# A change to a kernel

A Trainium2 kernel in raw Bass. Each change is traced through the code before it is run; then its result is given, and at the end why.

## The inputs

The reference program's inputs, by name, type and shape:

~~~text
L0_attn_x: float32 [8, 512, 256]
L0_attn_ln_w: float32 [2, 256]
L0_attn_ln_b: float32 [2, 256]
L0_attn_in_proj_w: float32 [2, 1160, 256]
L0_attn_conv_w: float32 [2, 640, 4]
L0_attn_conv_b: float32 [2, 640]
L0_attn_dt_bias: float32 [2, 8]
L0_attn_A_log: float32 [2, 8]
L0_attn_D: float32 [2, 8]
L0_attn_rms_w: float32 [2, 512]
L0_attn_out_proj_w: float32 [2, 256, 512]
L0_ffn_gate_w: float32 [256, 8]
L0_ffn_gate_b: float32 [8]
L0_ffn_w1: float32 [8, 256, 2048]
L0_ffn_b1: float32 [8, 2048]
L0_ffn_w2: float32 [8, 1024, 256]
L0_ffn_b2: float32 [8, 256]
~~~

## The kernel

This version passes the check below. Parts that the changes do not touch are left out, as marked.

~~~python
from contextlib import ExitStack
import concourse.bass as bass
from concourse import mybir
F32 = mybir.dt.float32
F16 = mybir.dt.float16
I32 = mybir.dt.int32
U32 = mybir.dt.uint32
ALU = mybir.AluOpType
ACT = mybir.ActivationFunctionType
AX = mybir.AxisListType
P = 128
NB, T, D = 8, 512, 256
NK = T // P
KD = D // P
NH, HD, DS = 8, 64, 64
DI = NH * HD
# ... lines 17 to 19 left out
DPROJ = 2 * DI + 2 * DS + NH
OX, OBC, ODT = DI, 2 * DI, 2 * DI + 2 * DS
# ... lines 22 to 56 left out
CONV_ORDER = ["c4", "c0", "c1", "c2", "c3"]
# ... lines 58 to 80 left out
        self.first, self.last, self.s3, self.before = first, last, s3, before
# ... lines 82 to 86 left out
class Chunk:
    def __init__(self, st, k):
# ... lines 89 to 91 left out
        self.kq, self.n = k % 2, NK * self.u + self.k
# ... lines 93 to 118 left out
def build(nc, x, w_in, conv_w, conv_b, ln_w, ln_b, dt_bias, a_log, d_skip, rms_w, w_out,
# ... lines 120 to 124 left out
    step_rows = nc.dram_tensor("step_rows", [2, NK * NH, P], F32, kind="Internal").ap()
    answer = nc.dram_tensor("answer", [NJ * P, D], F32, kind="Internal").ap()
    ctx = ExitStack()
    with ctx:
        def sb(name, shape, dt=F32):
            return ctx.enter_context(nc.sbuf_tensor(name, shape, dt))
        def sem(name):
            return ctx.enter_context(nc.semaphore(name))
# ... lines 133 to 158 left out
        def carver():
            at = [0]
            def carve(*shape, dt=F32, peek=False):
                n = 1
                for s in shape:
# ... lines 164 to 172 left out
                if len(shape) == 2:
                    ap = ap.rearrange("p (a b) -> p a b", a=shape[0])
                elif len(shape) == 3:
                    ap = ap.rearrange("p (a b c) -> p a b c", a=shape[0], b=shape[1])
                elif len(shape) == 4:
                    ap = ap.rearrange("p (a b c d) -> p a b c d", a=shape[0], b=shape[1], c=shape[2])
# ... lines 179 to 185 left out
        acc = carve(2, T)
# ... lines 187 to 191 left out
        dtb, aneg, dsk = carve(2, NH), carve(2, NH), carve(2, NH)
# ... lines 193 to 195 left out
        bT, cT = carve(2, T), carve(2, T)
        zs = carve(2, NK, DI)
        step_t, step_b = carve(2, P), carve(NK, NH * P)
        xs, dtx, xw, xd = carve(2, NH, HD), carve(2, NH, HD), carve(2, NH, HD), carve(2, NH, HD)
        decay, mix = carve(NH, P), carve(2, NH, P)
        bs = carve(2, NK, DS)
        ex = carve(2, 3, NK * NH)
        wdt = carve(2, NK, NH)
        wout_raw = [carve(NCT, D, peek=True)]
        y1, y2 = carve(2, NH, HD), carve(2, NH, HD)
        state, state_d = carve(2, NH, HD), carve(NH, HD)
# ... lines 207 to 214 left out
        dtr, nab, e1, l1 = carve(NK, NH), carve(NK, NH), carve(NK, NH), carve(NK, NH)
        dt_s, a_s = carve(2, NK, NH), carve(2, NK, NH)
# ... lines 217 to 223 left out
        g = carve(2, NH, HD)
# ... lines 225 to 265 left out
        py = ctx.enter_context(nc.psum_tensor("py", [P, T], F32))
        pz = ctx.enter_context(nc.psum_tensor("pz", [P, T], F32))
        CBT, IDENT4 = pe_[0][:, 0:P], pe_[1]
        def routing_temps(bank, first):
            def at(off, *shape):
                n = 1
                for s in shape:
                    n *= s
                ap = bank[:, first + off:first + off + n]
                return ap.rearrange("p (a b) -> p a b", a=shape[0]) if len(shape) == 2 else ap
# ... lines 276 to 278 left out
        LATE_LG, LATE_RK = py[:, 0:NK * NE], pz[:, 0:2 * NK * NE]
        CS, STEP, BTR = pm[:, 0:3 * NK * NH], pm[0:NK * NH, P:2 * P], pm[:, 0:NK * DS]
# ... lines 281 to 313 left out
        y_full, y_free = sem("y_full"), sem("y_free")
        z_full, z_free = sem("z_full"), sem("z_free")
        s_ready = sem("s_ready")
        sd_ready = sem("sd_ready")
        ysum_ready = sem("ysum_ready")
        g_ready = sem("g_ready")
# ... lines 320 to 341 left out
        w_raw_in = sem("w_raw_in")
        w_have = sem("w_have")
        bias_in = sem("bias_in")
        xh_ready, x_done = sem("xh_ready"), sem("x_done")
        high0 = sem("high0")
        bias_ready = sem("bias_ready")
        glu_done = [sem("glu_done0"), sem("glu_done1")]
        hi_done = [sem("hi_done0"), sem("hi_done1")]
        uf_ready, ul_ready = sem("uf_ready"), sem("ul_ready")
        gh_ready = sem("gh_ready")
        late_w = sem("late_w")
        xq_in = [sem(f"xq_in{i}") for i in range(WB)]
        f_t_full, f_t_free = sem("f_t_full"), sem("f_t_free")
        f_full = [sem(f"f_full{i}") for i in range(4)]
        silu_done = [sem("silu_done0"), sem("silu_done1")]
        act_done = sem("act_done")
        o_full, o_ready = sem("o_full"), sem("o_ready")
        ans_out = [sem(f"ans_out{i}") for i in range(WB)]
        c_plan = sem("c_plan")
        need_ready = sem("need_ready")
        x1_back = sem("x1_back")
        f_sum = sem("f_sum")
        got = [sem(f"got{b}") for b in range(NB)]
        f_var, f_rs, f_out = sem("f_var"), sem("f_rs"), sem("f_out")
        w_half, w_ready, b_ready = sem("w_half"), sem("w_ready"), sem("b_ready")
        f_scale = sem("f_scale")
        cleared = sem("cleared")
        slots_ready = sem("slots_ready")
        low_got = sem("low_got")
        out_done = sem("out_done")
        c_fin = sem("c_fin")
        N_PARAMS = 8
        N_CONSTS = 1
# ... lines 375 to 382 stand in the diff
            def turned(v):
                if v == 0:
                    return 1, 1
                return 0, 1 + 6 * v if v <= 10 else 69 + 8 * (v - 11)
            def load_hln(w):
                q = w % 2
                if w >= 2:
                    bank, fills = turned(w - 2)
                    sp.wait_ge(a_full[bank], fills)
                if w < NB:
                    sp.dma_start(hln[:, q], rows(x, w)).then_inc(hln_in[q], 16)
                else:
                    b = min(w - NB, NB - 1)
                    sp.wait_ge(stored[b % 2], 16 * (b // 2 + 1) + 16)
                    sp.dma_start(hln[:, q], rows(h1, b)).then_inc(hln_in[q], 16)
            load_hln(0)
            n_params = [0]
            def param(dst, src):
                sp.dma_start(dst, src).then_inc(params, 16)
                n_params[0] += 1
            for n, src in enumerate((ln_w, ln_b)):
                sp.dma_start(ln_two[:, n], src).then_inc(ln_in, 16)
            param(dtb, dt_bias.unsqueeze(0).to_broadcast([P, 2, NH]))
            param(aneg, a_log.unsqueeze(0).to_broadcast([P, 2, NH]))
            param(dsk, d_skip.unsqueeze(0).to_broadcast([P, 2, NH]))
            param(cw, conv_w)
            param(cb, conv_b)
            param(rmsw, rms_w)
            param(gw, gate_w.rearrange("(k p) e -> p k e", p=P))
            param(gb, gate_b.unsqueeze(0).to_broadcast([P, NE]))
            assert n_params[0] == N_PARAMS
            load_hln(1)
            for l in range(2):
# ... lines 416 to 422 left out
            def store_steps(v):
                sp.wait_ge(ex_ready, v + 1)
                sp.dma_start(step_rows[v % 2], step_t[0:NK * NH, v % 2]).then_inc(step_out, 16)
                sp.wait_ge(step_out, 16 * (v + 1))
            def spread_steps(v, k):
                if v > 0:
                    sp.wait_ge(scan_done, 2 * (NK * (v - 1) + k + 1))
                sp.dma_start(step_b[:, k], step_rows[v % 2, k * NH:(k + 1) * NH].rearrange("h t -> (h t)").unsqueeze(0)
                             .to_broadcast([P, NH * P])).then_inc(step_in[k], 16)
# ... lines 432 to 436 left out
            for u in range(MAMBA_UNITS + 1):
# ... lines 438 to 452 left out
                if 2 <= u < 2 + CLEAR_STEPS:
                    a, b = NTILE + (u - 2) * CLEAR, NTILE + (u - 1) * CLEAR
                    sp.dma_start(answer[a * P:b * P, :].rearrange("(j p) d -> p j d", p=P),
                                 zeros[:, 0:D].unsqueeze(1).to_broadcast([P, CLEAR, D])).then_inc(cleared, 16)
                if u == MAMBA_UNITS:
# ... lines 458 to 465 left out
                    sp.dma_start(b2a, b2.unsqueeze(0).to_broadcast([P, NE, D])).then_inc(bias_in, 16)
# ... lines 467 to 513 left out
        def _(pe):
# ... lines 515 to 518 left out
            def s1_fill(st, name):
                l, vq = st.next_layer, 1 - st.q
# ... lines 521 to 531 left out
                elif name == "dt":
# ... lines 533 to 537 left out
                    def go(bank):
                        for k in range(NK):
                            for n, (d, (a, b)) in enumerate(passes):
                                ins = pe.matmul(bank[:, k * NH:(k + 1) * NH], uT[:, vq, a, d, k * P:(k + 1) * P],
                                                win[:, l, b, d, ODT:ODT + NH], start=(n == 0), stop=(n == len(passes) - 1))
                        return ins
                elif name[0] == "c":
                    c = int(name[1])
                    def go(bank):
                        for n, (d, (a, b)) in enumerate(passes):
                            ins = pe.matmul(bank[:, :], win[:, l, b, d, OX + c * P:OX + (c + 1) * P], uT[:, vq, a, d, :],
                                            start=(n == 0), stop=(n == len(passes) - 1))
                        return ins
                else:
                    k = int(name[1])
                    def go(bank):
                        for n, (d, (a, b)) in enumerate(passes):
                            ins = pe.matmul(bank[:, :], uT[:, vq, a, d, k * P:(k + 1) * P], win[:, l, b, d, 0:DI],
# ... lines 556 to 615 left out
                    else:
                        s1_fill(st, n)
            def chunk_a(c):
                q, k = c.q, c.k
                tk = slice(k * P, (k + 1) * P)
                if k == 0:
                    pe.wait_ge(xc_done, 5 * c.u + 5)
                at_least(pe, pt_free, c.use("a"))
                for t in range(NCT):
                    ins = pe.transpose(pt[:, t * P:(t + 1) * P], xcT[:, q, t, tk], ident[:, :])
                ins.then_inc(pt_full, 1)
            def chunk_cb(c):
                q, n, k = c.q, c.n, c.k
                tk = slice(k * P, (k + 1) * P)
                if k == 0:
                    pe.wait_ge(xc_done, 5 * c.u + 1)
                at_least(pe, m_done, n)
                if c.st.s3 and k == 0:
                    pe.wait_ge(slot_ready, c.st.u - NB)
                pe.matmul(CBT, bT[0:DS, q, tk], cT[0:DS, q, tk], start=True, stop=True).then_inc(cb_full, 1)
            def steps(v, vq):
                pe.wait_ge(a_ready, v + 1)
                at_least(pe, out_free, NK * (v - 1))
                for s, w in enumerate((tri_le, tri_gt, ones)):
                    pe.matmul(CS[:, s * NK * NH:(s + 1) * NK * NH], w[:, :], a_s[:, vq].rearrange("p k h -> p (k h)"),
                              start=True, stop=True)
                pe.transpose(STEP, a_s[:, vq].rearrange("p k h -> p (k h)"), ident[:, :]).then_inc(cs_full, 1)
            def turn_b(v, vq, outs):
                pe.wait_ge(xc_done, 5 * v + 1)
                pe.wait_ge(ex_ready, v + 1)
                at_least(pe, out_free, outs)
                pe.sem_inc(hop, 1)
                for k in range(NK):
                    ins = pe.transpose(BTR[:, k * DS:(k + 1) * DS], bT[0:DS, vq, k * P:(k + 1) * P], ident[0:DS, 0:DS])
# ... lines 650 to 657 stand in the diff
                pe.wait_ge(m_done, n + 1)
                pe.wait_ge(dtx_ready, n + 1)
                at_least(pe, y_free, n)
                if c.st.first and c.k == 0:
                    pe.wait_ge(gate_ready, 1)
                for h in range(NH):
                    ins = pe.matmul(py[:, h * HD:(h + 1) * HD], mix[:, kq, h, :], dtx[:, kq, h, :], start=True, stop=True)
                ins.then_inc(y_full, 1)
            def chunk_s(c):
                q, k, kq = c.q, c.k, c.kq
# ... lines 668 to 675 stand in the diff
                gk = g[:, c.kq].rearrange("p h d -> p (h d)")
                for t in range(NCT):
                    ins = pe.transpose(pt[:, t * P:(t + 1) * P], gk[:, t * P:(t + 1) * P], ident[:, :])
                ins.then_inc(pt_full, 1)
            def chunk_d(c):
                pe.wait_ge(pt_free, c.use("o") + 1)
                at_least(pe, out_free, c.n)
                if c.st.first and c.k == 0:
                    pe.wait_ge(prepared, 2)
                if not c.st.last:
                    if c.k == 0:
                        pe.wait_ge(ex_ready, c.u + 2)
                    elif c.k == 1:
                        pe.wait_ge(bs_ready, c.u + 2)
                elif c.k == 0:
                    pe.wait_ge(bs_ready, c.u + 1)
                passes = [(t, ab) for t in range(NCT) for ab in PASSES]
                for n, (t, (a, b)) in enumerate(passes):
                    ins = pe.matmul(OUT, gT[:, c.kq, a, t, :], wout[:, c.layer, b, t, :],
                                    start=(n == 0), stop=(n == len(passes) - 1))
                ins.then_inc(out_full, 1)
            def prologue(st):
                do_fills(st, ["ln0"])
                do_fills(st, ["ln1"])
                do_fills(st, ["dt"])
                do_fills(st, ["c4"])
                do_fills(st, ["c0"])
                steps(0, 0)
                do_fills(st, ["c1"])
                turn_b(0, 0, 0)
                do_fills(st, ["c2"])
                gate_sums()
                chunk_cb(Chunk(st, NK))
# ... lines 709 to 981 left out
            result(NGRP, 1, ex_[1] % 2)
        @block.scalar
        def _(act_e):
            e = act_e
            def wait_fill(st, name):
                bank, before = st.fill(name)
                e.wait_ge(a_full[bank], before + 1)
                return bank, before
            def ln_out(st, name):
                bank, _ = wait_fill(st, name)
                d, ahead = int(name[2]), not (st.u == -1 and len(name) == 3) if isinstance(st.u, int) else True
                w, wq = (st.u + 2, st.q) if ahead else (0, 0)
                if not ahead and d == 0:
                    e.wait_ge(ln_wide, 1)
                e.sem_inc(hop, 1)
                for dst in (uT[:, wq, 0, d, :], uf[:, d, :]):
                    ins = e.activation(dst, pa[bank][:, :], ACT.Identity,
                                       scale=lnw[:, bass.ds(w, 1), d], bias=lnb[:, bass.ds(w, 1), d])
                ins.then_inc(a_free[bank], 1)
            def conv_first(st, c):
                idx = CONV_ORDER.index(c)
                l, m, mq = st.next_layer, 5 * (st.u + 1) + idx, (1 - st.q + idx) % 2
                bank, _ = wait_fill(st, c)
                at_least(e, xc_done, m - 1)
                ct = int(c[1])
                e.activation(acc[:, mq], pa[bank][:, :], ACT.Identity, scale=cw[:, l, ct, TAPS - 1:TAPS],
                             bias=cb[:, l, ct:ct + 1]).then_inc(acc_init, 1)
            def conv_silu(st, c):
                idx, ct, vq = CONV_ORDER.index(c), int(c[1]), 1 - st.q
                mq = (1 - st.q + idx) % 2
                bank, before = st.fill(c)
                e.wait_ge(a_free[bank], before + 1)
                if ct < NCT:
# ... lines 1015 to 1021 stand in the diff
                e.activation(zs[:, 1 - st.q, k, :], pa[bank][:, :], ACT.Silu, scale=1.0 / S1).then_inc(a_free[bank], 1)
            def softplus(st):
                v = st.u + 1
                e.preload_act_table_set("natural_log_exp_and_others")
                e.wait_ge(sp_in, v + 1)
                e.activation(e1, nab, ACT.Exp).then_inc(c_act, 1)
                e.wait_ge(c_act, v + 1)
                e.activation(l1, e1, ACT.Ln, bias=1.0).then_inc(sp_ln, 1)
            def steps(st):
                v, vq = st.u + 1, 1 - st.q
                e.wait_ge(cs_full, v + 1)
                at_least(e, step_out, 16 * (v - 1))
                e.activation(step_t[0:NK * NH, vq, 1:P], STEP[:, 1:P], ACT.Exp)
                e.activation(ex[:, vq].rearrange("p s n -> p (s n)"), CS, ACT.Exp).then_inc(ex_ready, 1)
            def b_rows(st):
                e.wait_ge(btr_full, st.u + 2)
                e.activation(bs[:, 1 - st.q].rearrange("p k n -> p (k n)"), BTR, ACT.Copy).then_inc(bs_ready, 1)
            def chunk_a(c):
                n, kq = c.n, c.kq
                e.wait_ge(pt_full, c.use("a") + 1)
                at_least(e, xd_ready, n - 1)
                e.activation(xs[:, kq].rearrange("p h d -> p (h d)"), pt[:, :], ACT.Copy).then_inc(pt_free, 1)
            def chunk_c(c):
                kq = c.kq
                e.wait_ge(pt_full, c.use("o") + 1)
                e.activation(gT[:, kq, 0].rearrange("p c t -> p (c t)"), pt[:, :], ACT.Copy, scale=SG).then_inc(gh_ready, 1)
            def squares(c):
                q, n, kq = c.q, c.n, c.kq
                e.wait_ge(g_ready, n + 1)
                at_least(e, ss_ready, n)
                e.activation(junk, g[:, kq].rearrange("p h d -> p (h d)"), ACT.Square, scale=DI ** -0.5,
                             accum_out=ss[:, q, c.k:c.k + 1]).then_inc(ss_ready, 1)
            def chunk_d(c):
# ... lines 1055 to 1057 left out
                e.activation(ob[:, c.q, c.k, :], OUT, ACT.Copy, scale=1.0 / S2).then_inc(out_free, 1)
            def end_scale(st):
                wq = 1 - st.q
                e.wait_ge(srs_ready, st.u)
                e.wait_ge(out_free, NK * st.u)
                e.sem_inc(hop, 1)
                for k in range(NK):
                    ins = e.activation(ob[:, wq, k, :], ob[:, wq, k, :], ACT.Copy, scale=srs[:, k:k + 1])
                ins.then_inc(h_scaled, 1)
            def h_out(st, half):
                bank, _ = wait_fill(st, f"t{half}")
                e.activation(hT[:, 2 * half:2 * half + 2].rearrange("p k d t -> p (k d t)"), pa[bank][:, :],
                             ACT.Copy).then_inc(a_free[bank], 1)
            def root_out(q, first, end_):
                e.wait_ge(ss_ready, NK * (MAMBA_UNITS - 1) + end_)
                e.activation(ssd[:, first:end_], ss[:, q, first:end_], ACT.Sqrt, bias=eps[:, 0:1]).then_inc(e_root, 1)
            def root_x1(st):
                e.wait_ge(r_var, st.u - NB)
                e.activation(rsd, rve, ACT.Sqrt).then_inc(e_root, 1)
            def ln_apply(w, wq):
                e.wait_ge(ln_rs, w + 1)
                for k in range(NK):
                    ins = e.activation(hln[:, wq, k, :], hln[:, wq, k, :], ACT.Identity, scale=rs[:, k:k + 1],
                                       bias=nb[:, k:k + 1])
                ins.then_inc(ln_done, 1)
            def x1_apply(st):
                wq = 1 - st.q
                e.wait_ge(r_rs, st.u - NB)
                before = st.h - 1 if wq == 1 else st.h
                e.wait_ge(stored[wq], 16 * before + 16)
                e.wait_ge(scattered[wq], 128 * (before - 4) + 16)
                e.sem_inc(hop, 1)
                for k in range(NK):
                    ins = e.activation(x1b[:, wq, k, 0:D], ob[:, wq, k, :], ACT.Identity, scale=rrs[:, k:k + 1],
                                       bias=rnb[:, k:k + 1])
# ... lines 1093 to 1099 stand in the diff
            def high_parts(n):
                if n == 0:
                    e.wait_ge(w_raw_in, 64)
                for a, b, scale in quarter(n):
                    ins = e.activation(w_split[:, 0, 0, a:b], w_raw[:, a:b], ACT.Copy, scale=scale)
                ins.then_inc(high0, 1)
            def prologue(st):
                ln_out(st, "ln0")
                ln_out(st, "ln1")
                rates()
                softplus(st)
                conv_first(st, "c4")
                steps(st)
                conv_first(st, "c0")
                conv_silu(st, "c4")
                conv_first(st, "c1")
                conv_silu(st, "c0")
                conv_first(st, "c2")
                conv_silu(st, "c1")
                conv_first(st, "c3")
                conv_silu(st, "c2")
                z_silu(st, 0)
                high_out(0)
                ln_apply(1, 1)
                z_silu(st, 1)
                conv_silu(st, "c3")
                z_silu(st, 2)
                chunk_a(Chunk(st, NK))
                ln_out(st, "ln0n")
                ln_out(st, "ln1n")
                b_rows(st)
                z_silu(st, 3)
            def first(st):
# ... lines 1133 to 1282 left out
            def epilogue(st):
# ... lines 1284 to 1291 left out
                e.activation(b1v, b1a[:, :, 0:NF], ACT.Copy, scale=S1).then_inc(bias_ready, 1)
                x1_apply(st)
                gap_tanh(st)
            def rows_out(i, r):
                e.wait_ge(f_t_full, WB * i + (r + 1))
                e.activation(xh[:, r % WB].rearrange("p d t -> p (d t)"), pt[:, 0:KD * P], ACT.Copy).then_inc(xh_ready, 1)
            def high_in(l, k):
                e.activation(win[:, l, 0, k], win_raw[:, l, k], ACT.Copy, scale=S1).then_inc(win_hi, 1)
            def high_out(l):
                e.wait_ge(wout_scaled, l + 1)
                e.activation(wout[:, l, 0], wout_raw[l], ACT.Copy).then_inc(wout_hi, 1)
# ... lines 1303 to 1317 left out
            def gate(i, r, half, ex_):
# ... lines 1319 to 1322 left out
                for f in range(4):
                    ff = NF + 4 * half + f
                    ins = e.activation(sg[:, half, f, :], GATE[half][:, f * P:(f + 1) * P], ACT.Silu,
                                       bias=b1a[:, bass.ds(ex_, 1), ff], scale=1.0 / S1)
                ins.then_inc(silu_done[half], 1)
            def high_part(i, r, half):
                e.wait_ge(glu_done[half], WB * i + (r + 1))
                e.activation(acth[:, r, 4 * half:4 * half + 4].rearrange("p f t -> p (f t)"), GLU[half][:, :],
                             ACT.Copy).then_inc(hi_done[half], 1)
            def tile(i, r, ex_):
# ... lines 1333 to 1339 left out
                e.activation(b_row[:, r], b2a[:, bass.ds(ex_, 1), :].rearrange("p o d -> p (o d)"), ACT.Copy,
# ... lines 1341 to 1345 left out
            e.activation(b2a, b2a, ACT.Copy, scale=S1 * S2).then_inc(bias_ready, 1)
# ... lines 1347 to 1352 left out
            e.activation(b_row[:, 0], b2a[:, bass.ds(first, 1), :].rearrange("p o d -> p (o d)"), ACT.Copy,
# ... lines 1354 to 1379 left out
        def _(dve):
# ... lines 1381 to 1398 left out
            def g_low(c):
                dve.wait_ge(gh_ready, c.n + 1)
                dve.scalar_tensor_tensor(gT[:, c.kq, 1].rearrange("p c t -> p (c t)"), pt[:, :], SG,
                                         gT[:, c.kq, 0].rearrange("p c t -> p (c t)"), ALU.mult,
                                         ALU.subtract).then_inc(pt_free, 1)
            def dt_first(st):
                l, v = st.next_layer, st.u + 1
                bank, _ = wait_fill(st, "dt")
                src = pa[bank][:, 0:NK * NH].rearrange("p (k h) -> p k h", k=NK)
                ins = dve.scalar_tensor_tensor(dtr, src, 1.0 / S1, dtb[:, l].unsqueeze(1).to_broadcast([P, NK, NH]),
# ... lines 1409 to 1412 left out
            def dt_last(st, ch):
                l, v, vq = st.next_layer, st.u + 1, 1 - st.q
                dve.wait_ge(sp_ln, v + 1)
                ch.link(dve.scalar_tensor_tensor(dt_s[:, vq], dtr, 0.0, l1, ALU.max, ALU.add))
                dve.tensor_tensor(a_s[:, vq], dt_s[:, vq], aneg[:, l].unsqueeze(1).to_broadcast([P, NK, NH]),
                                  ALU.mult).then_inc(a_ready, 1)
            def taps(st, c, ch):
                idx, ct, l = CONV_ORDER.index(c), int(c[1]), st.next_layer
                m, mq = 5 * (st.u + 1) + idx, (1 - st.q + idx) % 2
                bank, _ = st.fill(c)
                dve.wait_ge(acc_init, m + 1)
                for s in range(1, TAPS):
                    ins = dve.scalar_tensor_tensor(acc[:, mq, s:T], pa[bank][:, 0:T - s],
                                                   cw[:, l, ct, TAPS - 1 - s:TAPS - s], acc[:, mq, s:T],
# ... lines 1427 to 1444 left out
            def weigh(st):
                v, vq = st.u + 1, 1 - st.q
                dve.wait_ge(ex_ready, v + 1)
                dve.wait_ge(a_ready, v + 1)
                dve.tensor_tensor(wdt[:, vq].rearrange("p k h -> p (k h)"), ex[:, vq, 1],
                                  dt_s[:, vq].rearrange("p k h -> p (k h)"), ALU.mult).then_inc(wdt_ready, 1)
            def scan(c):
                dve.wait_ge(step_in[c.k], 16 * (c.u + 1))
                flat = decay.rearrange("p h t -> p (h t)")
                for h in range(2):
                    at_least(dve, m_done, c.n)
                    dve.tensor_tensor_scan(flat[:, h * T:(h + 1) * T], step_b[:, c.k, h * T:(h + 1) * T], IDENT4[:, :],
                                           0.0, ALU.mult, ALU.add).then_inc(scan_done, 1)
            def chunk_mix(c):
                n, kq = c.n, c.kq
                dve.wait_ge(scan_done, 2 * n + 2)
                dve.wait_ge(cb_full, n + 1)
                at_least(dve, y_full, n - 1)
                dve.tensor_tensor(mix[:, kq], decay, CBT.unsqueeze(1).to_broadcast([P, NH, P]),
                                  ALU.mult).then_inc(m_done, 1)
            def chunk_b1(c):
                if c.k > 0:
                    dve.wait_ge(z_full, c.u6 + 2 * c.k)
                    dve.tensor_tensor(y1[:, c.kq], pz.rearrange("p (h d) -> p h d", h=NH), over_p(ex[:, c.q, 0, c.k * NH:(c.k + 1) * NH]),
                                      ALU.mult).then_inc(z_free, 1)
            def chunk_b2(c):
                n, k, kq = c.n, c.k, c.kq
                dve.wait_ge(y_full, n + 1)
                at_least(dve, g_ready, n - 1)
                if k > 0:
                    dve.wait_ge(ysum_ready, 3 * c.u + k)
                    other = y1
                else:
                    dve.wait_ge(xd_ready, n + 1)
                    other = xd
                dve.tensor_tensor(y2[:, kq], py.rearrange("p (h d) -> p h d", h=NH), other[:, kq],
                                  ALU.add).then_inc(y_free, 1)
            def next_state(c):
# ... lines 1483 to 1490 stand in the diff
                dve.wait_ge(srs_ready, MAMBA_UNITS - 1 + n)
            def end_last(st, k):
                wq = 1 - st.q
                dve.wait_ge(hres_in[wq], 16 * st.h)
                dve.wait_ge(out_free, NK * (MAMBA_UNITS - 1) + k + 1)
                ins = dve.scalar_tensor_tensor(ob[:, wq, k, :], ob[:, wq, k, :], srs[:, k:k + 1],
                                               hres[:, wq, k, :], ALU.mult, ALU.add)
                if k % 2 == 1:
                    ins.then_inc(h_last, 1)
            def stats_last(st, half):
                dve.wait_ge(h_last, half + 1)
                for k in (2 * half, 2 * half + 1):
                    ins = dve.bn_stats(rst6[:, k, :], ob[:, 1 - st.q, k, :])
                return ins
            def moments(st, ch, ins):
                ch.link(ins)
                dve.sem_inc(hop, 1)
                for k in range(NK):
                    ins = dve.bn_aggr(rmv[:, k, :], rst6[:, k, :])
                ch.link(ins)
                at_least(dve, r_rs, st.u - NB - 1)
                dve.tensor_scalar(rnm, rmv[:, :, 0], -1.0, None, ALU.mult)
                dve.tensor_scalar(rve, rmv[:, :, 1], EPS, None, ALU.add).then_inc(r_var, 1)
            def root_rows(st):
                dve.wait_ge(e_root, 3)
                dve.reciprocal(rrs, rsd).then_inc(r_pow, 1)
                dve.wait_ge(r_pow, st.u - NB)
                dve.tensor_tensor(rnb, rnm, rrs, ALU.mult).then_inc(r_rs, 1)
            def s3_stats(st):
                ch = Chain(dve, c_dve3, 12, st.u - (NB + 1))
                wq = 1 - st.q
                dve.wait_ge(h_ready, st.u)
                for k in range(NK):
# ... lines 1524 to 1526 left out
            def s3_top(st, ch):
# ... lines 1528 to 1551 left out
                iota = iota_e[:, :].unsqueeze(1).to_broadcast([P, NK, NE])
                for s in range(2):
                    ins = dve.tensor_tensor(oh[:, s], iota, TOP_F[:, :, s].unsqueeze(2).to_broadcast([P, NK, NE]),
# ... lines 1555 to 1836 left out
            def cells(ap, n=NJT):
                return ap.unsqueeze(2).to_broadcast([1, n, NE])
# ... lines 1839 to 1844 left out
            def count_tiles():
# ... lines 1846 to 1848 left out
                step(dve.tensor_tensor(tcmp, cnt.unsqueeze(2).to_broadcast([P, NE, NTILE]),
                                       j128.unsqueeze(1).to_broadcast([P, NE, NTILE]), ALU.is_gt))
# ... lines 1851 to 1859 left out
            def places():
                step(dve.tensor_tensor(cmp_, jrow[:, :].unsqueeze(2).to_broadcast([P, NJT, NE]),
                                       end.unsqueeze(1).to_broadcast([P, NJT, NE]), ALU.is_ge))
# ... lines 1863 to 1870 left out
            def starts_of_tiles():
                step(dve.tensor_tensor(cmp_nt[0:1], cmp_[0:1], nt_p[0:1].unsqueeze(1).to_broadcast([1, NJT, NE]), ALU.mult))
                dve.tensor_reduce(stj[0:1], cmp_nt[0:1], AX.X, ALU.add)
            def parities():
                step(dve.tensor_tensor(cmp_[0:1], cmp_[0:1], sign[0:1, :].unsqueeze(1).to_broadcast([1, NJT, NE]), ALU.mult))
# ... lines 1876 to 1891 left out
            def plan_out():
                step(dve.tensor_tensor(usedj[0:1, 0:NJ], jrow[0:1, 0:NJ], end[0:1, NE - 2:NE - 1].to_broadcast([1, NJ]),
# ... lines 1894 to 1907 left out
            def rows_of_pick(s):
                step(dve.tensor_tensor(behind, route[:, :, s].unsqueeze(2).to_broadcast([P, NTILE, NE - 1]),
                                       qbase[:, 1:NE].unsqueeze(1).to_broadcast([P, NTILE, NE - 1]), ALU.is_ge))
                step(dve.tensor_tensor(behind, behind, moved.unsqueeze(1).to_broadcast([P, NTILE, NE - 1]), ALU.mult))
# ... lines 1912 to 1918 left out
            def tiles_needed():
# ... lines 1920 to 1922 left out
                step(dve.tensor_tensor(cmp7[0:1], n7[0:1].unsqueeze(2).to_broadcast([1, NB, NTILE]),
                                       j128[0:1].unsqueeze(1).to_broadcast([1, NB, NTILE]), ALU.is_gt))
                step(dve.tensor_reduce(t7[0:1], cmp7[0:1], AX.X, ALU.add))
                step(dve.tensor_scalar(t7[0:1], t7[0:1], end[0:1, NE - 2:NE - 1], None, ALU.add))
            def turns_needed():
                step(dve.tensor_tensor(cmpj[0:1], jrow[0:1, 0:NJ].unsqueeze(1).to_broadcast([1, NB, NJ]),
                                       t7[0:1].unsqueeze(2).to_broadcast([1, NB, NJ]), ALU.is_lt))
# ... lines 1930 to 2034 left out
                dve.wait_ge(c_fin, fin_steps[0])
            def spread_of(b):
                if b == 0:
                    dve.wait_ge(x1_back, 16 * NB)
                dve.wait_ge(got[b], 16 * LG)
                rows_b = total[:, b * LG:(b + 1) * LG, :]
                dve.tensor_tensor(rows_b, rows_b, high[:, b * LG:(b + 1) * LG, :], ALU.add).then_inc(f_sum, 1)
                dve.wait_ge(f_sum, b + 1)
                for k in range(LG):
                    ins = dve.bn_stats(fst[:, b, k], total[:, b * LG + k])
                fin_step(ins)
                for k in range(LG):
                    ins = dve.bn_aggr(fmv[:, b, k], fst[:, b, k])
                fin_step(ins)
                dve.tensor_scalar(fve[:, b], fmv[:, b, :, 1], EPS, None, ALU.add).then_inc(f_var, 1)
            def scale_of(b):
                dve.wait_ge(f_rs, b + 1)
                fin_step(dve.reciprocal(frs[:, b], fsd[:, b]))
                dve.scalar_tensor_tensor(fnb[:, b], fmv[:, b, :, 0], -1.0, frs[:, b], ALU.mult, ALU.mult
                                         ).then_inc(f_scale, 1)
            spread_of(0)
            for b in range(1, NB):
                spread_of(b)
                scale_of(b - 1)
            scale_of(NB - 1)
        @block.gpsimd
        def _(pool):
            own = [0]
            def next_(ins):
                own[0] += 1
                ins.then_inc(c_pool, 1)
                pool.wait_ge(c_pool, own[0])
            next_(pool.memset(zeros[:, :], 0.0))
            for s in range(2):
# ... lines 2069 to 2074 stand in the diff
            pool.iota(sign_i[:, :], [[0, NE // 2], [-2, 2]], base=1, channel_multiplier=0)
            pool.iota(jrow_i[:, :], [[1, NJT]], base=0, channel_multiplier=0)
            next_(pool.iota(jdum_i[:, :], [[0, NJT // WB], [P, WB]], base=DUMMY, channel_multiplier=0))
            pool.tensor_copy(sign[:, :], sign_i[:, :])
            pool.tensor_copy(jrow[:, :], jrow_i[:, :])
            next_(pool.tensor_copy(jdum[:, :], jdum_i[:, :]))
            pool.tensor_copy(iota_e[:, :], jrow[:, 0:NE])
            pool.tensor_scalar(qbase[:, :], jrow[:, 0:NE], float(QROWS), 0.0, ALU.mult, ALU.add)
            pool.tensor_scalar(count[:, :], jrow[:, 0:NE], float(QROWS), 0.0, ALU.mult, ALU.add)
            pool.tensor_scalar(later[:, :], jrow[:, 0:NE], -1.0, float(NE - 1), ALU.mult, ALU.add)
            pool.affine_select(out=tri_le[:, :], in_=ones[:, :], compare_op=ALU.is_ge, fill=0.0, base=0,
                               pattern=[[1, P]], channel_multiplier=-1)
            pool.affine_select(out=tri_lt[:, :], in_=ones[:, :], compare_op=ALU.is_gt, fill=0.0, base=0,
                               pattern=[[1, P]], channel_multiplier=-1)
            pool.affine_select(out=tri_gt[:, :], in_=ones[:, :], compare_op=ALU.is_gt, fill=0.0, base=0,
                               pattern=[[-1, P]], channel_multiplier=1)
            next_(pool.affine_select(out=ident[:, :], in_=ones[:, :], compare_op=ALU.is_equal, fill=0.0, base=0,
# ... lines 2092 to 2098 stand in the diff
                    if n > 0 and e > 0:
                        pool.wait_ge(w_raw_in, 16 * (4 * e + n))
                    a, b = n * WEX // 4, (n + 1) * WEX // 4
                    pool.dma_start(w_raw[:, a:b], w_exp[bass.ds(expert, 1), :, a:b].rearrange("o p n -> (o p) n")
                                   ).then_inc(w_raw_in, 16)
            def first_weights():
                for s in range(2):
                    pool.wait_ge(a_free[s], LAST_HB)
                pool.wait_ge(lead_ready, 1)
                load_weights(0)
            def split(e):
                p = e % 2
                for n in range(4):
                    for a, b, scale in quarter(n):
                        raw, high, low = w_raw[:, a:b], w_split[:, p, 0, a:b], w_split[:, p, 1, a:b]
                        pool.tensor_scalar(high, raw, scale, 0.0, ALU.mult, ALU.add)
                        next_(pool.tensor_scalar(raw, raw, scale, 0.0, ALU.mult, ALU.add))
                        ins = pool.tensor_tensor(low, raw, high, ALU.subtract)
                next_(ins)
                pool.sem_inc(w_have, 1)
            def link(ins, done, before):
                ins.then_inc(done, 1)
                pool.wait_ge(done, before + 1)
            def u_low(w, wq, st, name):
                (bank, before), d = st.fill(name), int(name[2])
                pool.wait_ge(a_free[bank], before + 1)
                pool.tensor_tensor(uT[:, wq, 1, d, :], uf[:, d, :], uT[:, wq, 0, d, :], ALU.subtract
                                   ).then_inc(ul_ready, 1)
            def rsqrt_ln(w):
                pool.wait_ge(ln_var, w + 1)
                at_least(pool, ln_done, w)
                link(pool.tensor_tensor(rs, ve, half_neg[:, :], ALU.pow), ln_pow, w)
                pool.tensor_tensor(nb, nm, rs, ALU.mult).then_inc(ln_rs, 1)
# ... lines 2132 to 2140 left out
            def rsqrt_x1(st):
                pool.wait_ge(r_var, st.u - NB)
                at_least(pool, x1_ready, st.u - (NB + 1))
                link(pool.tensor_tensor(rrs, rve, half_neg[:, :], ALU.pow), r_pow, st.u - (NB + 1))
                pool.tensor_tensor(rnb, rnm, rrs, ALU.mult).then_inc(r_rs, 1)
            def scatter(m, mq, first, end_):
                if first == 0:
                    pool.wait_ge(slot_ready, m + 1)
                    pool.wait_ge(x1_ready, m + 1)
                    pool.sem_inc(hop, 1)
                late = isinstance(m, int) and m >= BEFORE_LEAD
                for n in range(first, end_):
                    pool.indirect_dma_start(queue, bass.IndirectOffsetOnAxis(ap=slot[:, mq, n:n + 1], axis=0),
                                            x1b[:, mq, n % NK, :], None
                                            ).then_inc(late_rows if late else scattered[mq], 16)
            def scatter_before(st, first, end_):
                if st.s3 and not (isinstance(st.u, int) and st.u == NB + 1):
                    scatter(st.u - NB - 2, st.q, first, end_)
            def x_dt(c):
                q, n, k, kq = c.q, c.n, c.k, c.kq
                pool.wait_ge(pt_free, c.use("a") + 1)
                at_least(pool, y_full, n - 1)
                pool.tensor_tensor(dtx[:, kq], xs[:, kq], by_head(dt_s[:, q, k]), ALU.mult).then_inc(dtx_ready, 1)
            def x_w(c):
                q, k, kq, u6 = c.q, c.k, c.kq, c.u6
                pool.wait_ge(pt_free, c.use("a") + 1)
                pool.wait_ge(wdt_ready, c.u + 1)
                at_least(pool, z_full, (u6 + 1) if k == 2 else (u6 - 1 - 2 * k))
                pool.tensor_tensor(xw[:, kq], xs[:, kq], by_head(wdt[:, q, k]), ALU.mult).then_inc(xw_ready, 1)
            def x_d(c):
                n, kq = c.n, c.kq
                at_least(pool, y_free, n - 1)
                pool.tensor_tensor(xd[:, kq], xs[:, kq], by_head(dsk[:, c.layer]), ALU.mult).then_inc(xd_ready, 1)
# ... lines 2174 to 2180 stand in the diff
                pool.wait_ge(xd_ready, c.n + 1)
                pool.tensor_tensor(y1[:, c.kq], y1[:, c.kq], xd[:, c.kq], ALU.add).then_inc(ysum_ready, 1)
            def gated(c):
                n, k, kq = c.n, c.k, c.kq
                pool.wait_ge(y_free, n + 1)
                at_least(pool, ss_ready, n - 1)
                before = {0: -1, 1: 1, 2: 3, 3: 5}[k]
                if isinstance(c.u, int) and c.u == 0 and k < 2:
                    before = 0
                at_least(pool, pt_free, 8 * c.u + before if before or k >= 2 else 0)
                pool.tensor_tensor(g[:, kq], y2[:, kq], zs[:, c.q, k].rearrange("p (h d) -> p h d", h=NH),
                                   ALU.mult).then_inc(g_ready, 1)
            def prologue(st):
                u_low(0, 0, st, "ln0")
                u_low(0, 0, st, "ln1")
                scale_out()
                rsqrt_ln(1)
                x_w(Chunk(st, NK))
                u_low(1, 1, st, "ln0n")
                u_low(1, 1, st, "ln1n")
                x_dt(Chunk(st, NK))
                x_d(Chunk(st, NK))
            def first(st):
                c = [Chunk(st, k) for k in range(NK + 1)]
                gated(c[0])
                x_dt(c[1])
                x_w(c[1])
                scatter_before(st, 0, 1)
                scatter_before(st, 1, 2)
                x_d(c[1])
                x_dt(c[2])
                x_w(c[2])
                add_xd(c[1])
                scatter_before(st, 2, 3)
                rsqrt_ln(st.u + 2)
# ... lines 2216 to 2334 left out
            def widen():
                pool.wait_ge(ln_in, 32)
                for n, dst in enumerate((lnw, lnb)):
                    for l, first, end_ in ((0, 0, NB), (1, NB, 2 * NB + 1)):
                        ins = pool.tensor_copy(dst[:, first:end_], ln_two[:, n, l:l + 1].to_broadcast([P, end_ - first, KD]))
# ... lines 2340 to 2390 left out
def kernel(**inputs):
# ... lines 2392 to 2397 left out
    def columns(a, tiles):
        a = a.reshape((a.shape[0], tiles, P) + a.shape[2:])
# ... lines 2400 to 2422 left out
    for name, a in laid.items():
        a = _np.ascontiguousarray(a)
        arrays[f"in_{name}"] = a
        args.append(nc.dram_tensor(f"in_{name}", a.shape, _mybir.dt.from_np(a.dtype), kind="ExternalInput").ap())
# ... lines 2427 to 2430 left out
~~~

## The check

Each version is built for the chip and then run in the instruction-level simulator with its race detector on. The run must end, and the outputs must be finite and agree with the reference within bounds. A version can fail by a data race, a semaphore race, a deadlock, NaN or inf, wrong values, a read of memory that it has not written, or a refusal by the build. The simulator fills memory that was never written with NaN and refuses most reads of bytes that still belong to an earlier tile.

## Change 1, to the kernel above

~~~diff
--- before.py
+++ after.py
@@ -375,8 +375,9 @@
         GATE, VALUE, GLU = [pe_[0], pe_[1]], [pa[0], pa[1]], [pm, pz]
         def rows(dram, b):
             return dram[b].rearrange("(k p) d -> p k d", p=P)
+        HALVES = ((slice(0, DS), slice(0, NH // 2)), (slice(DS, P), slice(NH // 2, NH)))
         def over_p(ap, k=None):
-            return ap.unsqueeze(2).to_broadcast([ap.shape[0], NH, HD])
+            return ap.unsqueeze(2).to_broadcast([ap.shape[0], ap.shape[1], HD])
         block = ctx.enter_context(nc.Block())
         @block.sync
         def _(sp):
@@ -650,8 +651,8 @@
                 ins.then_inc(btr_full, 1)
             def chunk_z(c):
                 pe.wait_ge(z_free, c.u6 + 2 * c.k - 1)
-                pe.matmul(pz[:, :], cT[0:DS, c.q, c.k * P:(c.k + 1) * P],
-                          state[0:DS, (c.k - 1) % 2].rearrange("p h d -> p (h d)"),
+                pe.matmul(pz[:, :], cT[:, c.q, c.k * P:(c.k + 1) * P],
+                          state[:, (c.k - 1) % 2].rearrange("p h d -> p (h d)"),
                           start=True, stop=True).then_inc(z_full, 1)
             def chunk_y(c):
                 n, kq = c.n, c.kq
@@ -668,8 +669,10 @@
                 pe.wait_ge(xw_ready, 3 * c.u + k + 1)
                 at_least(pe, z_free, c.u6 + 2 * k)
                 pe.wait_ge(bs_ready, c.u + 1)
-                pe.matmul(pz[0:DS, :], bs[:, q, k, :], xw[:, kq].rearrange("p h d -> p (h d)"),
-                          start=True, stop=True).then_inc(z_full, 1)
+                for rows_, heads in HALVES:
+                    ins = pe.matmul(pz[rows_, heads.start * HD:heads.stop * HD], bs[:, q, k, :],
+                                    xw[:, kq, heads].rearrange("p h d -> p (h d)"), start=True, stop=True)
+                ins.then_inc(z_full, 1)
             def chunk_c(c):
                 pe.wait_ge(g_ready, c.n + 1)
                 pe.wait_ge(pt_free, c.use("o"))
@@ -1015,7 +1018,8 @@
                     ins = e.activation(xcT[:, vq, ct, :], acc[:, mq], ACT.Silu)
                 else:
                     e.activation(bT[0:DS, vq], acc[0:DS, mq], ACT.Silu)
-                    ins = e.activation(cT[0:DS, vq], acc[DS:P, mq], ACT.Silu)
+                    e.activation(cT[0:DS, vq], acc[DS:P, mq], ACT.Silu)
+                    ins = e.activation(cT[DS:P, vq], acc[DS:P, mq], ACT.Silu)
                 ins.then_inc(xc_done, 1)
             def z_silu(st, k):
                 bank, _ = wait_fill(st, f"z{k}")
@@ -1093,7 +1097,10 @@
                 ins.then_inc(x1_ready, 1)
             def first_state(c):
                 e.wait_ge(z_full, c.u6 + 1)
-                e.activation(state[0:DS, 0].rearrange("p h d -> p (h d)"), pz[0:DS, :], ACT.Copy).then_inc(z_free, 1)
+                for rows_, heads in HALVES:
+                    ins = e.activation(state[rows_, 0, heads].rearrange("p h d -> p (h d)"),
+                                       pz[rows_, heads.start * HD:heads.stop * HD], ACT.Copy)
+                ins.then_inc(z_free, 1)
             def gap_tanh(st):
                 e.wait_ge(gap_ready, st.u - NB)
                 e.activation(p2, gap, ACT.Tanh, scale=0.5).then_inc(p2_ready, 1)
@@ -1483,8 +1490,10 @@
                 k, kq = c.k, c.kq
                 dve.wait_ge(z_full, c.u6 + 2 * k + 1)
                 dve.wait_ge(sd_ready, 2 * c.u + k)
-                dve.tensor_tensor(state[0:DS, kq], pz[0:DS].rearrange("p (h d) -> p h d", h=NH), state_d[0:DS],
-                                  ALU.add).then_inc(z_free, 1)
+                for rows_, heads in HALVES:
+                    ins = dve.tensor_tensor(state[rows_, kq, heads], pz[rows_].rearrange("p (h d) -> p h d", h=NH)[:, heads],
+                                            state_d[rows_, heads], ALU.add)
+                ins.then_inc(z_free, 1)
             def roots(first, end_, n):
                 dve.wait_ge(e_root, n)
                 dve.reciprocal(srs[:, first:end_], ssd[:, first:end_]).then_inc(srs_ready, 1)
@@ -2069,6 +2078,7 @@
                 row = DUMMY + s * P
                 pool.dma_start(queue[row:row + P, :], zeros[:, :]).then_inc(scattered[s], 16)
             pool.memset(step_t[0:NK * NH, :, 0:1], 0.0)
+            pool.memset(state.rearrange("p a h d -> p (a h d)"), 0.0)
             next_(pool.memset(ones[:, :], 1.0))
             pool.memset(half_neg[:, :], -0.5)
             pool.memset(eps[:, :], EPS)
@@ -2092,7 +2102,7 @@
                                      pattern=[[-1, P]], channel_multiplier=1))
             pool.sem_inc(consts, 1)
             def by_head(ap):
-                return ap.unsqueeze(2).to_broadcast([ap.shape[0], NH, HD])
+                return ap.unsqueeze(2).to_broadcast([ap.shape[0], ap.shape[1], HD])
             def load_weights(e):
                 expert = pool.value_load(at_pos[0:1, e:e + 1], min_val=0, max_val=NE - 1)
                 for n in range(4):
@@ -2174,7 +2184,7 @@
             def old_state(c):
                 q, k, u6 = c.q, c.k, c.u6
                 pool.wait_ge(z_free, u6 + 2 * k - 1)
-                pool.tensor_tensor(state_d[0:DS], state[0:DS, (k - 1) % 2], by_head(ex[0:DS, q, 2, k * NH:(k + 1) * NH]),
+                pool.tensor_tensor(state_d, state[:, (k - 1) % 2], by_head(ex[:, q, 2, k * NH:(k + 1) * NH]),
                                    ALU.mult).then_inc(sd_ready, 1)
             def add_xd(c):
                 pool.wait_ge(z_free, c.u6 + 2 * c.k)
~~~

### Trace

1. Hunks in order.
 - `HALVES` is new: partitions 0:64 with heads 0:4, and 64:128 with heads 4:8. `over_p` broadcasts by `ap.shape[1]` instead of `NH`.
 - `chunk_z`: both operands grow from 64 to 128 partitions (`cT`, `state`), into `pz`.
 - `chunk_s`: one matmul into `pz[0:DS, :]` becomes two, into `pz[0:64, 0:256]` and `pz[64:128, 256:512]`, with one `z_full`.
 - `conv_silu` for c4: a third ACTIVATE writes `cT[DS:P, vq]`; `xc_done` moves to it.
 - `first_state` and `next_state`: two half instructions each, with one `z_free`.
 - Pool start: new `memset` of all of `state`.
 - `by_head` uses `ap.shape[1]`; `old_state` runs on 128 partitions of `state_d`, `state` and `ex`.

2. Helper shapes. `over_p` is seen on `ex[:, c.q, 0, k*NH:(k+1)*NH]`, which is [128, 8]. `by_head` is seen on `dt_s[:, q, k]`, `wdt[:, q, k]`, `dsk[:, c.layer]` and the `ex` slice, all [128, 8]. Each broadcast is still [128, 8, 64], so printed callers are unchanged.

3. The arithmetic. After `chunk_s`, rows 0:64 hold `bs.T @ xw` for heads 0-3 and rows 64:128 the same 64 state rows for heads 4-7. `chunk_z` computes, for head h, the sum over 128 rows of `cT[p,t] * state[p,h]`. For h = 1, rows 64:128 must be zero; for h = 5, rows 0:64 must be zero and `cT[64:128]` must equal `cT[0:64]`.
 The two ACTIVATEs from `acc[DS:P, mq]` give identical copies. So the result equals the old one provided the off blocks are zero and finite.

4. Who writes the off blocks of `state`? `pool.memset(state.rearrange("p a h d -> p (a h d)"), 0.0)` clears both slots on 128 partitions. `carve(2, NH, HD)` yields a contiguous 3-D view, so the regrouping is legal. The later printed writers are `first_state` on `state[rows_, 0, heads]` and `next_state` on `state[rows_, kq, heads]`, diagonal blocks only. For k = 0, 1, 2 the slots are 0, 1, 0; the next unit starts again at slot 0. The off blocks stay zero through the last unit.

5. Is that memset ordered before its readers and later writers? It has no increment, but `next_(pool.memset(ones...))` follows, and so do Pool's `xw_ready` increments. The Trainium skill's GPSIMD page has each Q7 core go through instructions in order, and completion requires all eight cores, so a later Pool completion implies the memset's.
 The page's warning concerns a Pool reader of another core's partitions. `old_state` reads the same partitions it owns, and long after a semaphore wait.
 The chain for the first unit is: `x_w` increments `xw_ready`; `chunk_s` waits on `xw_ready`; `z_full` rises; `first_state` waits `c.u6 + 1`; `z_free` rises; `chunk_z` at k = 1 waits `u6 + 1`. DVE's first write follows `z_full` as well. The order is closed.

6. Could the memset destroy early-loaded data through an overlay? `wout_raw = [carve(NCT, D, peek=True)]` stands just before `y1`. With `NCT` = DI/P = 4, it is 4 x 256 x 4 = 4096 bytes per partition, and `y1` alone is 2 x 8 x 64 x 4 = 4096 bytes. The view ends where `y2` begins, so `state` is not under it. The carving of `win_raw` and `wout_raw[1]` is left out, so nothing further is read into it. No printed line places early data on `state`.

7. Upper `cT`. `chunk_z` now reads `cT[64:128]`. It is written before `xc_done`, which now sits on the last of three ACTIVATEs; ACT is a strict FIFO per the skill's PSUM page, so the increment covers the earlier two. `chunk_cb` at k = 0 waits `5 * c.u + 1`, which is c4's increment as c4 is first in `CONV_ORDER`. `chunk_z` comes later on PE.
 For reuse of the slot, the lower half already had `chunk_z` as a reader in the same instruction, so whatever holds back a rewrite of `cT[0:DS]` against it holds back the third ACTIVATE, which is later on the same queue.
 `acc` is released to `conv_first` by `xc_done`, which now includes the extra read. The new ACTIVATE keeps partitions 64:128 on both sides, so it is legal.

8. `chunk_s` operands. The stationary `bs[:, q, k, :]` is 128 x 64 and the moving `xw[:, kq, heads]` is 128 x 256. The second output starts at partition 64, a legal column tile position. Each output stays in one bank (256 fp32 columns).
 Does the second `start=True` clear the first result? The zero region is the bank times the quadrants written: 0-1 for the first, 2-3 for the second. They are disjoint, each group is one matmul, and only bits are cleared, never data.
 Do the two collide? Both use all 128 rows, so there is one row tile; different column tiles may write one bank. Matmuls complete in program order, so `z_full` on the second covers the first.

9. Are the unwritten corners of `pz` read? `first_state` reads `pz[rows_, heads.start * HD:heads.stop * HD]`, that is 0:256 on the low rows and 256:512 on the high rows. `next_state` takes `pz[rows_]` viewed [64, 8, 64] and sliced by `heads`: the same bytes. `chunk_b1` reads the whole bank, but only after `chunk_z` wrote all 128 x 512. No unwritten byte is read.

10. Semaphore counts for a unit: `z_full` goes s0, z1, s1, z2, s2, z3 = 6, as before, since each split pair increments once. `first_state` waits u6+1; `chunk_b1` at k = 1 waits u6+2; `next_state` at k = 1 waits u6+3; `chunk_b1` at k = 3 waits u6+6. `z_free` likewise is one per reader. No count shifts and no wait was removed, so no hang appears.

11. `old_state`. `ex[:, q, 2, ...]` on partitions 64:128 comes from `CS = pm[:, 0:3*NK*NH]`, written by matmuls with a 128-column stationary (`ones`), and ACT's Exp covers all 128. `state` is fully defined, so `state_d` is finite everywhere. No PSUM operand is used on Pool.
 Reuse of `state_d`: at k = 2 Pool waits `z_free` u6+3+... = u6+2*2-1 = u6+3, which is `next_state` at k = 1, incremented after its second half; VectorE is FIFO. Reuse of `state`: `next_state` at k = 2 writes slot 0, last read by `old_state` at k = 1 and `chunk_z` at k = 1, both behind its waits on `sd_ready` and `z_full`. Next unit's `first_state` waits for s0, after z3 in PE order, so z3 has finished reading slot 0.

12. `next_state` halves: one PSUM input, one SBUF input and an SBUF output, all starting at partition 64 in the second. The two-SBUF-input quadrant hang cannot arise. The two halves touch disjoint bytes, so no wait between them is needed; the same holds for `first_state`.

13. Weighing. The riskiest new access is `chunk_z`'s read of the off-diagonal blocks of `state`; it is closed by the whole-tile `pool.memset(state...)` together with the `xw_ready`, `z_full`, `z_free` chain. Next is the matmul at PSUM partition 64, legal by the column tile rule. The leftover doubt is in unseen overlays and the builder's handling of that fp32 column tile. The forecast is a pass.

Verdict before the run: it passes the check (chance of passing: 88 in 100).

### Result

The version passed the check. It also gave the right result on a Trainium2 chip.

## Why change 1 passed

A near version failed with a data race:

~~~text
RaceCondition: Serialization hazard (Pool instruction with Q7 core 4 reading SBUF partitions 64-79 then Pool instruction with Q7 core 0 reading SBUF partitions 64-79): the earlier instruction is Pool instruction #61 and engine Pool is only synchronized with Pool instructions through #59 when the current instruction issues; two Q7 cores both reading, or both writing, the same 16 SBUF partitions at the same time can corrupt data and hang the Pool engine (seen on trn2 hardware). Make the Pool engine wait for the earlier instruction's completion before it issues the current one.
Earlier instruction:
[cut]
~~~

From that version to this one:

~~~diff
--- before.py
+++ after.py
@@ -2185,8 +2185,6 @@
                 q, k, u6 = c.q, c.k, c.u6
                 pool.wait_ge(z_free, u6 + 2 * k - 1)
-                for rows_, heads in HALVES:
-                    ins = pool.tensor_tensor(state_d[rows_, heads], state[rows_, (k - 1) % 2, heads],
-                                             by_head(ex[rows_, q, 2, k * NH + heads.start:k * NH + heads.stop]), ALU.mult)
-                ins.then_inc(sd_ready, 1)
+                pool.tensor_tensor(state_d, state[:, (k - 1) % 2], by_head(ex[:, q, 2, k * NH:(k + 1) * NH]),
+                                   ALU.mult).then_inc(sd_ready, 1)
             def add_xd(c):
                 pool.wait_ge(z_free, c.u6 + 2 * c.k)
~~~

The easiest place to break it was `old_state` on Pool. The diagonal layout suggests walking `HALVES` there, as `first_state` and `next_state` do. The near version did so: its second instruction started at partition 64. Q7 cores are counted from an operand's start partition, so core 0 of that instruction reads partitions 64-79. An instruction starting at partition 0 and covering all 128 has core 4 read them.

The message reports core 4 then core 0 on 64-79, with Pool synchronized only through #59 when #61 was the earlier instruction. The later one is the upper half: among the lines that differ, only it has a core 0 that reads partitions 64-79. #61 starts at partition 0 and reaches past partition 64, so it is a wider Pool instruction before the two halves; the low half has only cores 0-3. The message as printed does not name the pair.

This version issues one `pool.tensor_tensor(state_d, state[:, (k - 1) % 2], ...)` from partition 0, so each 16 partitions keep the same core. The rule comes from the message; the GPSIMD page adds that program order does not order the cores against each other.

The single instruction also processes the off-diagonal blocks. They stay zero because `pool.memset(state.rearrange("p a h d -> p (a h d)"), 0.0)` clears them and later writers touch only diagonal blocks. `chunk_z` sums over them, so this zero is needed for correct values.

The trace in hindsight. The forecast was right. Steps 3, 4, 7 and 8 decided it: the block-diagonal product, the zeroed blocks, the second copy of `cT` and the disjoint quadrants. Step 11 treats `old_state` at full width, but neither it nor step 5 asks whether different Q7 cores could meet on one group of 16 partitions; step 5 only notes that `old_state` reads the partitions it owns. Step 13 ranks `chunk_z` as riskiest and does not name the Pool hazard, which this version avoids. Step 6 left open the carving of `win_raw` and `wout_raw[1]`, which is not printed. The run settles both doubts of step 13 for this version: the column tile at partition 64 was accepted, and no overlay spoiled the results, on the chip as well.

To carry over. When work is split into partition halves, check each Pool instruction's start partition: one starting at 64 after a full-width one puts two Q7 cores on the same 16 partitions unless Pool waits for the earlier instruction's completion.
